# A change to a kernel

A Trainium2 kernel in raw Bass. Each change is traced through the code before it is run; then its result is given, and at the end why.

## The inputs

The reference program's inputs, by name, type and shape:

~~~text
L0_attn_x: float32 [16, 512, 256]
L0_attn_Wq: float32 [256, 256]
L0_attn_bq: float32 [256]
L0_attn_Wk: float32 [256, 256]
L0_attn_bk: float32 [256]
L0_attn_Wv: float32 [256, 256]
L0_attn_bv: float32 [256]
L0_attn_Wf: float32 [256, 256]
L0_attn_bf: float32 [256]
L0_ffn_router_w: float32 [256, 16]
L0_ffn_wg_r: float32 [16, 256, 64]
L0_ffn_wu_r: float32 [16, 256, 64]
L0_ffn_wd_r: float32 [16, 64, 256]
L0_ffn_wg_s: float32 [2, 256, 128]
L0_ffn_wu_s: float32 [2, 256, 128]
L0_ffn_wd_s: float32 [2, 128, 256]
~~~

## The kernel

This version passes the check below. Parts that the changes do not touch are left out, as marked.

~~~python
from contextlib import ExitStack
import concourse.bass as bass
from concourse import mybir
F32 = mybir.dt.float32
F32R = mybir.dt.float32r
BF16 = mybir.dt.bfloat16
F16 = mybir.dt.float16
I32 = mybir.dt.int32
ALU = mybir.AluOpType
ACT = mybir.ActivationFunctionType
X = mybir.AxisListType.X
P = 128
B, S, D = 16, 512, 256
H, HD = 16, 16
NT = S // P
ND = D // P
E = 16
ME, MS = 64, 128
NSH = 2
GH = 4
NG = H // GH
UNITS = 10
SETS = ((0, 4), (4, 8), (8, 10))
HB = P // HD
PARTS = 3
ROWS_S = 6 * HD + 3
ROWS_P = ROWS_S + 2
QB = (0, 0, 0, 1, 1, 2)
KB = (0, 1, 2, 0, 1, 0)
EPS = 1e-5
BIG = 1e30
VR = 32
VW = HD + 1
GROUPS = (((0, 6), (6, 16)), ((0, 11), (11, 16)))
RT = 256
N_BIAS = 6
N_ONES = 3
def group_of(l, b):
    for g, (b0, b1) in enumerate(GROUPS[l]):
        if b0 <= b < b1:
            return g
def group_size(l, g):
    return GROUPS[l][g][1] - GROUPS[l][g][0]
CAP = max(group_size(l, g) for l in range(2) for g in range(len(GROUPS[l]))) * S + RT
SPARE = E * CAP
ALL_GROUPS = tuple((l, g) for l in range(2) for g in range(len(GROUPS[l])))
LAST = GROUPS[1][-1][0]
def n_tiles(l, g):
    return group_size(l, g) * S * 2 // RT + E - 1
class Book:
    def __init__(self):
        self.events = {}
        self.final = False
class Signal:
    def __init__(self, ctx, nc, book, name, unit=1):
        self.sem = ctx.enter_context(nc.semaphore(name))
        self.name, self.unit, self.book = name, unit, book
        if not book.final:
            book.events[name] = {}
        self.events = book.events[name]
        self.value = 0
    def step(self, *key):
        self.value += self.unit
        if not self.book.final:
            assert key not in self.events, (self.name, key)
            self.events[key] = self.value
        assert self.events[key] == self.value, (self.name, key)
        return self.sem, self.unit
    def at(self, *key):
        return self.sem, self.events[key] if self.book.final else 1
NAMES = ("PE", "ACT", "DVE", "POOL", "SP")
NORMS = ("moments", "centre", "norm", "transpose")
LAYERED = ("logits", "route", "rank", "position", "gate", "up", "split", "down", "put", "gather", "combine")
BANKS = {"row": 3, "score": 2, "out": 1, "fill": 3}
def norm_buffer(kind, l, b):
    return 1 if kind == "att" else b % 2 if l == 0 else 0
def act_buffer(kind, l, b):
    return 0 if kind == "att" else b % 2 if l == 0 else 1
def y_buffer(l, b):
    return 1 + (b - LAST) % 4 if l == 1 and b >= LAST else 0
class Plan:
    def __init__(self):
        self.queues = {n: {} for n in NAMES}
        self.size = {}
        self.order = {n: [] for n in NAMES}
        self.before, self.bank, self.index = {}, {}, {}
        self.known = set()
    def part(self, at, engine, cost, piece, needs=(), takes=(), lag=0.2):
        name, *of = piece
        line = (name, *of[:2]) if name in NORMS else (name, of[0]) if name in LAYERED else name
        self.queues[engine].setdefault(line, []).append(
            (at, len(self.known), (piece, engine), cost, lag, needs, takes))
        self.known.add((piece, engine))
    def homes(self, kind):
        if kind.startswith("bank/"):
            return list(range(8))
        return list(range(self.size.get(kind, 1)))
    def run(self):
# ... lines 99 to 101 left out
                queue.sort(key=lambda part: part[:2])
                for part in queue:
                    for need in part[5]:
                        assert need in self.known, (part[2], need)
            heads[n] = {kind: 0 for kind in self.queues[n]}
        done, free, tenant, turn, in_use = {}, {n: 0.0 for n in NAMES}, {}, {}, {}
        now, events, self.end = 0.0, [], 0.0
        def finished(freed):
            return all(key in done and done[key][0] <= now for key in freed)
        def place(kind, who):
            if kind.startswith("bank/"):
                use = kind[5:]
                mine = in_use.setdefault(use, [])
                mine[:] = [freed for freed in mine if not finished(freed)]
                if len(mine) >= self.limit(use):
                    return None
                best = None
                for i in range(8):
                    old = tenant.get(("bank", i))
                    if old is None or finished(old[1]):
                        when = -1.0 if old is None else max(done[key][0] for key in old[1])
                        if best is None or when < best[0]:
                            best = when, i
                return None if best is None else ("bank", best[1])
            i = turn.get(kind, 0) % self.size.get(kind, 1)
            old = tenant.get((kind, i))
            return (kind, i) if old is None or finished(old[1]) else None
        while True:
            for n in NAMES:
                if free[n] > now:
                    continue
                best = None
                for kind, queue in self.queues[n].items():
                    i = heads[n][kind]
                    if i == len(queue):
                        continue
                    part = queue[i]
                    if best is not None and best[0][:2] < part[:2]:
                        continue
                    if not all(key in done and done[key][1] <= now for key in part[5]):
                        continue
                    got = []
                    for what, who, freed in part[6]:
                        home = place(what, who)
                        if home is None:
                            break
                        got.append((home, what, who, freed))
                    else:
                        best = part, kind, got
                if best is None:
                    continue
                (_, _, key, cost, lag, _, _), kind, got = best
                heads[n][kind] += 1
                self.order[n].append(key[0])
                for home, what, who, freed in got:
                    old = tenant.get(home)
                    tenant[home] = who, freed
                    if home[0] == "bank":
                        self.bank[who] = home[1]
                        in_use[what[5:]].append(freed)
                    else:
                        self.before[who] = None if old is None else old[0]
                        self.index[who] = home[1]
                        turn[what] = turn.get(what, 0) + 1
                free[n] = now + cost
# ... lines 167 to 177 left out
        assert not left, left
    def limit(self, use):
        return BANKS[use]
    def started(self, key, now, cost):
        pass
def set_of(u):
    return next(c for c, (u0, u1) in enumerate(SETS) if u0 <= u < u1)
def schedule():
# ... lines 186 to 188 left out
    def part(at, engine, cost, piece, *needs, **more):
        plan.part(at, engine, cost, piece, needs, **more)
    def bank(use, key, *freed):
        return "bank/" + use, key, freed
    def moments_and_norm(at, kind, l, b, ready):
        moments, centre, norm = ((name, kind, l, b) for name in ("moments", "centre", "norm"))
        buffer = norm_buffer(kind, l, b)
        freed = [(("transpose", kind, l, b, d), "PE") for d in range(ND)]
        if kind == "ffn":
            freed.append((("position", l, b), "POOL landed"))
        part(at, "DVE", 2.15, moments, ready, takes=[("mom_" + kind, ("mom", kind, l, b), [(norm, "ACT")])])
        part(at + 0.01, "POOL", 1.05, moments, (moments, "DVE"))
        part(at + 0.02, "DVE", 0.2, centre, (moments, "POOL"))
        part(at + 0.02, "ACT", 2.07, norm, (centre, "DVE"),
             takes=[(f"xn{buffer}", ("xn", kind, l, b), freed)])
    def transposes(at, kind, l, b, ready):
        used = [(("up", l, b, NSH - 1), "PE")] if kind == "ffn" else \
            [(("qk", b, 1, w), "PE") for w in range(2)] + [(("v", b, 1), "PE")]
        for d in range(ND):
            piece = "transpose", kind, l, b, d
            takes = [bank("fill", ("xt", kind, l, b, d), (piece, "DVE"))]
            if d == 0:
                takes.append((f"act{act_buffer(kind, l, b)}", ("act", kind, l, b), used))
            part(at, "PE", 0.6, piece, ready, takes=takes, lag=0.3)
            part(at, "ACT", 0.6, piece, (piece, "PE"))
            part(at, "DVE", 0.69, piece, (piece, "ACT"))
    def split(kind, l, b):
        return [(("transpose", kind, l, b, d), "DVE") for d in range(ND)]
# ... lines 217 to 230 left out
    def shared(at, l, b):
# ... lines 232 to 244 left out
        for half in range(2):
            down = "down", l, b, half
            part(at[4 + half], "PE", 1.65, down, *[(("split", l, b, j), "POOL") for j in range(NSH)],
                 takes=[bank("fill", ("y", l, b, half), (down, "DVE"))], lag=0.3)
            part(at[4 + half], "DVE", 0.69, down, (down, "PE"))
        part(at[6], "SP", 0.4, ("put", l, b), *[(("down", l, b, half), "DVE") for half in range(2)], lag=3.7)
    def tile(at, l, g, j, pace=1.0):
        x, weights, flip, hidden, made, put = (
            (name, l, g, j) for name in ("tile x", "tile weights", "tile transpose", "tile hidden", "tile out",
                                         "tile put"))
        sent = [(("position", l, b), "POOL") for b in range(*GROUPS[l][g])]
        part(at - 2.5, "SP", 0.8, x, (("fill", l, g), "SP"), *sent,
             takes=[("t_x", ("t_x", l, g, j), [(flip, "PE")])], lag=4.0)
        part(at - 2.5, "SP", 0.9, weights, (("table", l, g), "DVE"), (("expert weights",), "SP"),
             takes=[("t_w", ("t_w", l, g, j), [(made, "PE")])], lag=4.0)
        part(at, "PE", 0.65, flip, (x, "SP"), takes=[
            bank("fill", ("tx", l, g, j), (flip, "ACT")), ("t_xt", ("t_xt", l, g, j), [(hidden, "PE")])], lag=0.3)
        part(at, "ACT", 0.58, flip, (flip, "PE"))
        part(at + 0.6 * pace, "PE", 1.1, hidden, (flip, "ACT"), (weights, "SP"), takes=[
            bank("fill", ("tgu", l, g, j), (hidden, "DVE")), ("t_th", ("t_th", l, g, j), [(hidden, "DVE")]),
            ("t_h", ("t_h", l, g, j), [(made, "PE")])], lag=0.3)
        part(at + 0.6 * pace, "ACT", 0.38, hidden, (hidden, "PE"))
        part(at + 0.6 * pace, "DVE", 0.84, hidden, (hidden, "ACT"))
        part(at + 1.0 * pace, "PE", 1.1, made, (hidden, "DVE"), takes=[
            bank("fill", ("ty", l, g, j), (made, "ACT"))], lag=0.3)
        part(at + 1.0 * pace, "ACT", 0.6, made, (made, "PE"),
             takes=[("t_y", ("t_y", l, g, j), [(put, "SP landed")])])
        part(at + 2.0 * pace, "SP", 0.57, put, (made, "ACT"), lag=3.0)
    def gathering(at, l, b):
        g = group_of(l, b)
        made = [(("tile put", l, g, j), "SP") for j in range(n_tiles(l, g))]
        gather, combine = ("gather", l, b), ("combine", l, b)
        part(at, "DVE", 1.15, gather, (("table", l, g), "DVE"), (("position", l, b), "POOL"), *made)
        tail = y_buffer(l, b) > 0
        needs = [(("score", B - 1, NG - 1, UNITS - 1), "PE")] if tail else []
        part(at, "POOL", 9.8, gather, (gather, "DVE"), *needs, takes=[
            ("y_tail" if tail else "y_tok", ("y_tok", l, b), [(combine, "DVE")])], lag=2.5)
        if l == 0:
            part(at, "SP", 0.45, gather, (("put", 0, b), "SP"),
                 takes=[("x_att", ("x_att", b), [(("put", 1, b), "SP landed")])], lag=3.7)
        else:
            part(at, "SP", 0.45, gather, (("put", 1, b), "SP"),
                 takes=[("x_ffn", ("x_ffn", 1, b), [(("out", b), "SP landed")])], lag=3.7)
        part(at + 0.5, "DVE", 3.5, combine, (gather, "POOL"), (gather, "SP"))
# ... lines 289 to 294 left out
    part(20.4, "SP", 2.0, ("stack rows",), lag=4.0)
    def feed_forward(g, begin, step, tiles_from, pace):
        b0, b1 = GROUPS[0][g]
        scale = min(1.0, step / 8)
# ... lines 299 to 309 left out
    def sort(at, l, g):
        part(at, "DVE", 2.7, ("table", l, g), *[(("position", l, b), "DVE") for b in range(*GROUPS[l][g])])
        n = ALL_GROUPS.index((l, g))
        old = [(("fill", *ALL_GROUPS[n - 1]), "SP")] if n else []
        part(at + 0.1, "SP", 13.0, ("fill", l, g), (("table", l, g), "DVE"), *old, lag=4.0)
# ... lines 315 to 371 left out
        for m, at in ((0, 9.3), (1, 16.3)):
# ... lines 373 to 403 left out
        pace = max(1.0, (start + 16 * B - t) / n_tiles(1, g))
# ... lines 405 to 412 left out
def build(nc, book, plan, a, out):
    ctx = ExitStack()
    with ctx:
        def sb(name, shape, dt=F32):
            return ctx.enter_context(nc.sbuf_tensor(name, shape, dt))
        def signal(name, unit=1):
            return Signal(ctx, nc, book, name, unit)
        before, order, index = plan.before, plan.order, plan.index
        bank = [ctx.enter_context(nc.psum_tensor(f"bank{i}", [P, 512], F32)) for i in range(8)]
        def psum(*key):
            return bank[plan.bank[key]]
        x_store = nc.dram_tensor("x_store", (B, S, D), F32).ap()
        sorted_x = {(l, g): nc.dram_tensor(f"sorted_x{l}{g}", (SPARE + RT, D), F32).ap()
                    for l, g in ALL_GROUPS}
        sorted_y = {(l, g): nc.dram_tensor(f"sorted_y{l}{g}", (n_tiles(l, g) * RT, D), F32).ap()
                    for l, g in ALL_GROUPS}
        expert_w = nc.dram_tensor("expert_w", (E, P, ND * P + D), F32).ap()
        o_store = nc.dram_tensor("o_store", (B, NG, P, S), F32).ap()
# ... lines 431 to 447 left out
        hs_buf = [[sb(f"hs_buf{j}{c}", [P, S], F32R) for c in range(2)] for j in range(NSH)]
        p_buf = [sb(f"p_buf{c}", [P, u1 - u0, S]) for c, (u0, u1) in enumerate(SETS)]
        o_raw = sb("o_raw", [P, S])
        o_pack = sb("o_pack", [P, 2, S])
        den = sb("den", [P, S])
        t_x = [sb(f"t_x{i}", [P, 2, D]) for i in range(3)]
        t_w = [sb(f"t_w{i}", [P, ND * P + D]) for i in range(3)]
        t_xt = [sb(f"t_xt{i}", [P, ND, RT]) for i in range(2)]
        t_th = sb("t_th", [ME, RT])
        t_h = [sb(f"t_h{i}", [ME, RT]) for i in range(2)]
        t_y = [sb(f"t_y{i}", [P, 2, D]) for i in range(3)]
        stats = sb("stats", [P, NT, 6])
        mom = sb("mom", [P, 5, NT])
        mean = {k: sb(f"mean_{k}", [P, NT]) for k in ("att", "ffn")}
        var_eps = {k: sb(f"var_eps_{k}", [P, NT]) for k in ("att", "ffn")}
        rstd = {k: sb(f"rstd_{k}", [P, NT]) for k in ("att", "ffn")}
        offset = {k: sb(f"offset_{k}", [P, NT]) for k in ("att", "ffn")}
        minus_half = sb("minus_half", [P, NT])
        qk_part = [sb(f"qk_part{i}", [P, PARTS, S], BF16) for i in range(2)]
# ... lines 467 to 514 left out
        tx_out, t_tanh, ty_out = (signal(n) for n in ("tx_out", "t_tanh", "ty_out"))
# ... lines 516 to 520 left out
        th_step = signal("th_step")
# ... lines 522 to 537 left out
        def sem(name):
            return ctx.enter_context(nc.semaphore(name))
# ... lines 540 to 551 left out
        def att_dst(c, w, k):
            ap = w_attn[:, c, w, k, :]
            return ap.rearrange("p (m d h) -> p m h d", m=ND, h=HB) if w < 2 else \
                ap.rearrange("p (m h d) -> p m h d", m=ND, h=HB)
        def att_src(w, k):
            return raw_attn[:, w, k, :].rearrange("p (m h d) -> p m h d", m=ND, h=HB)
# ... lines 558 to 560 left out
        def x_of(kind, l, b):
            return x_att[b % 3] if kind == "att" or l == 1 else x_ffn[b % 2]
        def forward(h):
            return h < H // 2
        def keys(h, qt):
            return (0, P * (qt + 1)) if forward(h) else (P * qt, S)
        def tile_of(g, hh, r):
            kt = r if forward(GH * g) else NT - 1 - r
            q0, q1 = (P * kt, S) if forward(GH * g) else (0, P * (kt + 1))
            unit = (hh, GH + hh, 2 * GH + hh // 2, GH + hh)[r]
            col = (0, 0, 256 * (hh % 2), 384)[r]
            return kt, unit, col, q0, q1
        def unit_tiles(g, u):
            return [(hh, r) for hh in range(GH) for r in range(NT) if tile_of(g, hh, r)[1] == u]
        def row_col(g, hh, r):
            return tile_of(g, hh, r)[2] if forward(GH * g) or r % 2 == 0 else 0 if r == 3 else P
        def row_tile(g, hh, r):
            return NT - 1 - r if forward(GH * g) else r
        def p_of(u):
            c = set_of(u)
            return p_buf[c][:, u - SETS[c][0], :]
        block = ctx.enter_context(nc.Block())
        @block.sync
        def _(sp):
# ... lines 585 to 588 left out
            def rows(t, row):
                return t[bass.ds(row, RT), :].rearrange("(i p) d -> p i d", p=P)
            def do(name, *of):
# ... lines 592 to 601 left out
                elif name == "expert weights":
# ... lines 603 to 606 left out
                    for half in range(2):
                        sp.dma_start(expert_w[:, ME * half:ME * half + ME, ND * P:], w["wd_r"]).then_inc(staged, 16)
                elif name == "stack rows":
                    sp.dma_start(q_stack[6 * HD:ROWS_S, :, :], a["q_rows"]).then_inc(aug_in, 16)
                    sp.dma_start(k_stack[6 * HD:ROWS_P, :, :], a["k_rows"]).then_inc(aug_in, 16)
                elif name == "fill":
                    l, g = of
                    sp.wait_ge(*table_step.at(l, g, "fill"))
                    for e in range(E):
                        row = sp.value_load(fill_i[0:1, e:e + 1])
                        sp.dma_start(rows(sorted_x[l, g], row), zeros[:, :].unsqueeze(1).broadcast_to((P, 2, D))
                                     ).then_inc(*filled.step(l, g, e))
                elif name == "tile x":
                    l, g, j = of
                    i = index["t_x", l, g, j]
                    if j == 0:
                        sp.wait_ge(*table_step.at(l, g, "row"))
                        sp.wait_ge(*filled.at(l, g, E - 1))
                        if (l, g) == (0, 0):
                            sp.wait_ge(spare_in, 16 * len(ALL_GROUPS))
                        b0, b1 = GROUPS[l][g]
                        for b in range(max(b0, b1 - 2), b1):
# ... lines 629 to 632 left out
                    sp.dma_start(t_x[i][:, :, :], rows(sorted_x[l, g], row)).then_inc(*tx_in[i].step(*of))
                elif name == "tile weights":
                    l, g, j = of
                    i = index["t_w", l, g, j]
# ... lines 637 to 639 left out
                            sp.wait_ge(staged, 16 * 6)
                    if before["t_w", l, g, j]:
                        sp.wait_ge(*ty_full.at(*before["t_w", l, g, j][1:]))
                    e = sp.value_load(tile_i[l, g][j:j + 1, 0:1])
                    sp.dma_start(t_w[i][:, :], expert_w[bass.ds(e, 1)].rearrange("e p x -> p (e x)")
                                 ).then_inc(*tw_in[i].step(*of))
                elif name == "tile put":
                    l, g, j = of
                    i = index["t_y", l, g, j]
                    sp.wait_ge(*ty_out.at(*of))
                    sp.dma_start(sorted_y[l, g][RT * j:RT * j + RT].rearrange("(i p) d -> p i d", p=P),
                                 t_y[i][:, :, :]).then_inc(*ty_put[i].step(*of))
                elif name == "gather":
                    l, b = of
                    if l == 0:
                        if b >= 3:
                            sp.wait_ge(*x_put[1, b % 3].at(b - 3))
                        sp.wait_ge(*x_put[0, b % 2].at(b))
                        sp.dma_start(x_att[b % 3][:, :, :], kept[b]).then_inc(*x_got[0, b % 3].step(b))
# ... lines 659 to 704 left out
            for i, n in enumerate(("bq", "bk")):
                for m in range(ND):
                    sp.dma_start(bias_qk[:, i, m:m + 1],
                                 a["L0_attn_" + n][P * m:P * m + P].rearrange("(h d) -> d h", h=HB),
                                 allow_slow_non_contiguous=True).then_inc(bias_in, 16)
            sp.dma_start(bias_v[:, :], a["L0_attn_bv"].rearrange("(k d) -> d k", d=P),
                         allow_slow_non_contiguous=True).then_inc(bias_in, 16)
            sp.dma_start(bias_f[:, :], a["L0_attn_bf"].rearrange("(o d) -> o d", o=1)
                         .broadcast_to((P, D))).then_inc(bias_in, 16)
# ... lines 714 to 723 left out
        def _(pe):
            tenant = {}
            def take(key, freed, *freed_key):
                i = plan.bank[key]
                if i in tenant:
                    old, old_key = tenant[i]
                    pe.wait_ge(*old.at(*old_key))
                tenant[i] = freed, freed_key
                return bank[i]
            def product(dst, left, right, first, last):
                pe.matmul(dst, left(0), right(0), start=first, stop=False, skip_group_check=True)
                pe.matmul(dst, left(0), right(1), start=False, stop=False, skip_group_check=True)
                return pe.matmul(dst, left(1), right(0), start=False, stop=last, skip_group_check=True)
            def act_ready(*key):
                pe.wait_ge(*act_hi.at(*key, ND - 1))
                pe.wait_ge(*act_lo.at(*key, ND - 1))
            def token_product(ps, half, src, w):
                for i in range(2):
                    t = 2 * half + i
                    for d in range(ND):
                        ins = product(ps[:, D * i:D * i + D], lambda c: src[:, c, d, P * t:P * t + P],
                                      lambda c: w_attn[:, c, w, d, :], i == 0 and d == 0, d == ND - 1)
                return ins
            def do(piece, name, *of):
# ... lines 748 to 817 left out
                elif name == "tile transpose":
                    l, g, j = of
                    i = index["t_x", l, g, j]
                    pe.wait_ge(*tx_in[i].at(*of))
                    ps = take(("tx", *of), tx_out, *of)
                    for d in range(ND):
                        for t in range(2):
                            ins = pe.transpose(ps[:, RT * d + P * t:RT * d + P * t + P],
                                               t_x[i][:, t, P * d:P * d + P], ident32)
                    ins.then_inc(*tx_full.step(*of))
                elif name == "tile hidden":
                    l, g, j = of
                    pe.wait_ge(*tw_in[index["t_w", l, g, j]].at(*of))
                    pe.wait_ge(*tx_out.at(*of))
                    ps = take(("tgu", *of), th_step, *of, "u")
                    weights, xt = t_w[index["t_w", l, g, j]], t_xt[index["t_xt", l, g, j]]
                    for d in range(ND):
                        ins = pe.matmul(ps[:, 0:RT], weights[:, P * d:P * d + P], xt[:, d, :], start=(d == 0),
                                        stop=(d == ND - 1))
                    ins.then_inc(*tgu_full.step(*of))
                elif name == "tile out":
                    l, g, j = of
                    pe.wait_ge(*th_step.at(*of, "u"))
                    ps = take(("ty", *of), ty_out, *of)
                    weights, hidden = t_w[index["t_w", l, g, j]], t_h[index["t_h", l, g, j]]
                    for t in range(2):
                        ins = pe.matmul(ps[:, D * t:D * t + D], hidden[:, P * t:P * t + P],
                                        weights[0:ME, ND * P:ND * P + D], start=(t == 0), stop=(t == 1),
                                        skip_group_check=True)
                    ins.then_inc(*ty_full.step(*of))
                elif name == "qk":
                    b, m, w = of
                    if b == 0:
                        pe.wait_ge(*w_lo.at("attn", 3 * ND - 1))
                    act_ready("att", 0, b)
                    xt = act_t[act_buffer("att", 0, b)]
                    ps = take(piece, qk_step, *of)
                    for d in range(ND):
                        ins = product(ps[:, :], lambda c: w_attn[:, c, w, d, P * m:P * m + P],
                                      lambda c: xt[:, c, d, :], d == 0, d == ND - 1)
                    ins.then_inc(*qk_full.step(*of))
                elif name == "v":
# ... lines 860 to 862 left out
                    act_ready("att", 0, b)
                    ps = take(piece, v_out, b, half)
                    token_product(ps, half, act_t[act_buffer("att", 0, b)], 2).then_inc(*v_full.step(*of))
                elif name == "bias":
# ... lines 867 to 953 left out
        def _(act):
            def do(name, *of):
# ... lines 956 to 985 left out
                elif name == "split":
                    l, b, j = of
                    act.wait_ge(*h_step.at(*of, "u"))
                    if before["hs", *of]:
                        act.wait_ge(*y_full.at(*before["hs", *of][1:3], 1))
                    act.activation(hs_buf[j][0][:, :], h_buf[:, :], ACT.Copy).then_inc(*h_hi.step(*of))
                elif name == "norm":
                    kind, l, b = of
# ... lines 994 to 1004 left out
                elif name == "tile transpose":
# ... lines 1006 to 1009 left out
                    act.activation(t_xt[index["t_xt", l, g, j]][:, :, :].rearrange("p k t -> p (k t)"),
                                   psum("tx", *of)[:, :], ACT.Copy).then_inc(*tx_out.step(*of))
                elif name == "tile hidden":
                    act.wait_ge(*tgu_full.at(*of))
                    if before["t_th", *of]:
                        act.wait_ge(*th_step.at(*before["t_th", *of][1:], "g"))
                    act.activation(t_th[:, :], psum("tgu", *of)[0:ME, 0:RT], ACT.Tanh, scale=0.5
                                   ).then_inc(*t_tanh.step(*of))
                elif name == "tile out":
                    l, g, j = of
                    i = index["t_y", l, g, j]
                    act.wait_ge(*ty_full.at(*of))
                    if before["t_y", l, g, j]:
                        act.wait_ge(*ty_put[i].at(*before["t_y", l, g, j][1:]))
                    act.activation(t_y[i][:, :, :].rearrange("p t d -> p (t d)"), psum("ty", *of)[:, :],
                                   ACT.Copy).then_inc(*ty_out.step(*of))
                elif name == "qk":
                    b, m, w = of
                    act.wait_ge(*qk_full.at(*of))
                    if before["qk_part", b, m, w]:
                        _, old, old_m, _ = before["qk_part", b, m, w]
                        act.wait_ge(*scattered[w, old_m].at(old, 5))
                    act.activation(qk_part[w][:, 0, :], psum("qk", *of)[:, :], ACT.Identity,
                                   bias=bias_qk[:, w, m:m + 1]).then_inc(*qk_first.step(*of))
                elif name == "qk rest":
                    b, m, w = of
                    act.wait_ge(*qk_step.at(*of))
                    act.activation(qk_part[w][:, 1, :], rest[w][:, :], ACT.Copy).then_inc(*qk_second.step(*of))
                elif name == "v":
                    b, half = of
# ... lines 1040 to 1047 left out
                elif name == "score":
# ... lines 1049 to 1051 left out
                    if u == SETS[c][0] and before["p", b, g, c]:
                        act.wait_ge(*o_full.at(*before["p", b, g, c][1:]))
                    act.activation(p_of(u), psum("score", *of)[:, :], ACT.Exp).then_inc(*exp_done.step(*of))
                elif name == "o put":
                    b, g = of
# ... lines 1057 to 1064 left out
                elif name == "shift out":
# ... lines 1066 to 1073 left out
                    act.activation(shift_t[p % 2][:, :], psum("shift", b, p)[0:2 * GH * NT, 0:P // 2].bitcast(BF16),
                                   ACT.Copy).then_inc(*shift_out.step(b, p))
                    act.wait_ge(*shift_out.at(b, p))
                    act.dma_start(q_stack[ROWS_S:ROWS_P, GH * p:GH * p + GH, :], shift_t[p % 2][:, :]
# ... lines 1078 to 1085 left out
            act.wait_ge(set_done, 4)
            act.activation(w_route[:, :, 0:E], raw_route, ACT.Copy).then_inc(*w_hi.step("route"))
            for i, (what, w) in enumerate((("gate", w_gate), ("up", w_up), ("down", w_down))):
                act.activation(w[:, 0, :, :].rearrange("p k n -> p (k n)"), raw_shared[:, i, :], ACT.Copy
                               ).then_inc(*w_hi.step(what))
            for piece in order["ACT"]:
                do(*piece)
        @block.vector
        def _(dve):
            def moments(kind, l, b):
# ... lines 1096 to 1124 left out
                dve.scalar_tensor_tensor(var_eps[kind][:, :], mom[:, 3, :], 0.25, mom[:, 4, :], ALU.mult,
                                         ALU.add).then_inc(*norm_step.step(*key, "eps"))
            def centre(kind, l, b):
                dve.wait_ge(*rstd_done.at(kind, l, b))
                dve.wait_ge(*norm_step.at(kind, l, b, "mean"))
                dve.scalar_tensor_tensor(offset[kind][:, :], mean[kind][:, :], -1.0, rstd[kind][:, :], ALU.mult,
                                         ALU.mult).then_inc(*norm_step.step(kind, l, b, "offset"))
            def rest_free(*who):
                if before["rest", *who]:
                    dve.wait_ge(*qk_third.at(*before["rest", *who][2:]))
            def wide(i):
                return top[:, i, :].unsqueeze(2).broadcast_to((P, NT, E))
            def choose(l, b):
                def done(name, ins):
                    ins.then_inc(*route_step.step(l, b, name))
                    dve.wait_ge(*route_step.at(l, b, name))
# ... lines 1141 to 1143 left out
                done("sum", dve.tensor_reduce(logit[:, :, :], psum("route", l, b)[:, :]
                     .rearrange("p (t m) -> p t m", m=P)[:, :, 0:2 * E]
                     .rearrange("p t (c e) -> p t e c", e=E), X, ALU.add))
# ... lines 1147 to 1156 left out
                done("one2", dve.tensor_tensor(two, pick, wide(1), ALU.is_equal))
                dve.tensor_tensor(both[:, :, :], one, two, ALU.add).then_inc(*route_step.step(l, b, "both"))
            def shares(l, b):
                def done(name, ins):
                    ins.then_inc(*route_step.step(l, b, name))
                    dve.wait_ge(*route_step.at(l, b, name))
# ... lines 1163 to 1168 left out
                dve.scalar_tensor_tensor(share[:, b], e_top[:, :, :], 0.25,
                                         top[:, 7, :].unsqueeze(1).broadcast_to((P, 2, NT)),
                                         ALU.mult, ALU.mult).then_inc(*route_step.step(l, b, "share"))
            def place(l, b):
                def done(name, ins):
                    ins.then_inc(*place_step.step(l, b, name))
                    dve.wait_ge(*place_step.at(l, b, name))
                g = group_of(l, b)
                n = b - GROUPS[l][g][0]
                old = base[l, g, n % 2][:, :] if n else region
                ps = psum("rank", l, b)
                dve.wait_ge(*rank_full.at(l, b))
                if n:
                    dve.wait_ge(*place_step.at(l, b - 1, "base"))
                done("rank", dve.tensor_tensor(ranked[:, :, :], ps[:, 0:NT * E].rearrange("p (t e) -> p t e", e=E),
                                               old.unsqueeze(1).broadcast_to((P, NT, E)), ALU.add))
                dve.tensor_tensor(base[l, g, (n + 1) % 2][:, :], ps[:, NT * E:NT * E + E], old, ALU.add
                                  ).then_inc(*place_step.step(l, b, "base"))
                for k in range(2):
                    done(("mine", k), dve.tensor_tensor(placed[:, k], chosen[:, k], ranked[:, :, :], ALU.mult))
                with nc.allow_low_precision(reason="a sum of one whole number and zeros"):
                    dve.tensor_reduce(position[:, b], placed[:, :, :, :], X, ALU.add
                                      ).then_inc(*place_step.step(l, b, "position"))
            def table(l, g):
                def done(name, ins):
                    ins.then_inc(*table_step.step(l, g, name))
                    dve.wait_ge(*table_step.at(l, g, name))
# ... lines 1196 to 1201 left out
                done("fill", dve.tensor_copy(fill_i[:, :], now))
# ... lines 1203 to 1217 left out
                def done(name, ins):
                    ins.then_inc(*find_step.step(l, b, name))
                    dve.wait_ge(*find_step.at(l, b, name))
# ... lines 1221 to 1231 left out
                dve.tensor_tensor(at, at, beyond_rows[:, :], ALU.subtract).then_inc(*find_step.step(l, b, "at"))
# ... lines 1233 to 1250 left out
            def do(name, *of):
# ... lines 1252 to 1271 left out
                elif name == "gate":
# ... lines 1273 to 1276 left out
                    dve.scalar_tensor_tensor(h_buf[:, :], th_buf[:, :], 1.0, psum("gate", *of)[:, :], ALU.add,
                                             ALU.mult).then_inc(*h_step.step(*of, "g"))
                elif name == "up":
                    dve.wait_ge(*h_step.at(*of, "g"))
                    dve.wait_ge(*up_full.at(*of))
                    dve.tensor_tensor(h_buf[:, :], psum("up", *of)[:, :], h_buf[:, :], ALU.mult
                                      ).then_inc(*h_step.step(*of, "u"))
                elif name == "down":
# ... lines 1285 to 1287 left out
                    x = x_of("ffn", l, b)[:, at, :]
                    dve.scalar_tensor_tensor(x, psum("y", *of)[:, :].rearrange("p (t d) -> p t d", d=D), 0.25, x,
                                             ALU.mult, ALU.add).then_inc(*x_new.step("ffn", *of))
                elif name == "tile hidden":
                    l, g, j = of
                    i = index["t_h", l, g, j]
                    dve.wait_ge(*t_tanh.at(*of))
                    if before["t_h", *of]:
                        dve.wait_ge(*ty_full.at(*before["t_h", *of][1:]))
                    ps = psum("tgu", *of)
                    dve.scalar_tensor_tensor(t_h[i][:, :], t_th[:, :], 1.0, ps[0:ME, 0:RT], ALU.add, ALU.mult
                                             ).then_inc(*th_step.step(*of, "g"))
                    dve.wait_ge(*th_step.at(*of, "g"))
                    dve.tensor_tensor(t_h[i][:, :], ps[ME:P, 0:RT], t_h[i][:, :], ALU.mult
                                      ).then_inc(*th_step.step(*of, "u"))
                elif name == "combine":
                    l, b = of
                    x = x_of("att" if l == 0 else "ffn", 0, b)
                    y = tail_y[y_buffer(l, b)]
                    dve.wait_ge(*x_got[l, b % (3 - l)].at(b))
                    dve.wait_ge(*gathered[y_buffer(l, b)].at(l, b, 2 * NT - 1))
                    dve.wait_ge(*route_step.at(l, b, "share"))
                    for k in range(2):
                        for t in range(NT):
                            if k:
                                dve.wait_ge(*combined.at(l, b, t))
                            dve.scalar_tensor_tensor(x[:, t, :], y[:, k, t, :], share[:, b, k, t:t + 1], x[:, t, :],
                                                     ALU.mult, ALU.add).then_inc(*combined.step(l, b, NT * k + t))
                elif name == "qk":
                    b, m, w = of
                    dve.wait_ge(*qk_first.at(*of))
                    rest_free("qk", *of)
                    dve.scalar_tensor_tensor(rest[w][:, :], psum("qk", *of)[:, :], bias_qk[:, w, m:m + 1],
                                             qk_part[w][:, 0, :], ALU.add, ALU.subtract
                                             ).then_inc(*qk_step.step(*of))
                elif name == "bias":
                    dve.wait_ge(*bias_full.at())
                    dve.tensor_tensor(bias_f[:, :], psum("bias")[:, 0:D], bias_f[:, :], ALU.add
                                      ).then_inc(*bias_step.step("sum"))
                elif name == "row":
                    maximum(*of)
# ... lines 1329 to 1378 left out
            for i, (what, w) in enumerate((("gate", w_gate), ("up", w_up), ("down", w_down))):
                dve.wait_ge(*w_hi.at(what))
                dve.tensor_tensor(w[:, 1, :, :].rearrange("p k n -> p (k n)"), raw_shared[:, i, :],
                                  w[:, 0, :, :].rearrange("p k n -> p (k n)").bitcast(F32), ALU.subtract
                                  ).then_inc(*w_lo.step(what))
            for piece in order["DVE"]:
                do(*piece)
        @block.gpsimd
        def _(pool):
            def do(name, *of):
# ... lines 1389 to 1403 left out
                elif name == "gather":
# ... lines 1405 to 1407 left out
                    if b == GROUPS[l][g][0]:
                        n = n_tiles(l, g)
                        for j in range(n - 3, n):
                            pool.wait_ge(*ty_put[index["t_y", l, g, j]].at(l, g, j))
                    if before["y_tok", l, b]:
                        pool.wait_ge(*combined.at(*before["y_tok", l, b][1:], 2 * NT - 1))
# ... lines 1414 to 1429 left out
                elif name == "bias":
                    b, = of
                    if b == 0:
                        pool.wait_ge(*bias_step.at("sum"))
                    pool.wait_ge(*normal.at("att", 0, b, NT - 1))
                    x = x_att[b % 3]
# ... lines 1436 to 1469 left out
_INS = ["L0_attn_x", "L0_attn_Wq", "L0_attn_bq", "L0_attn_Wk", "L0_attn_bk", "L0_attn_Wv", "L0_attn_bv",
        "L0_attn_Wf", "L0_attn_bf", "L0_ffn_router_w", "L0_ffn_wg_r", "L0_ffn_wu_r", "L0_ffn_wd_r",
        "L0_ffn_wg_s", "L0_ffn_wu_s", "L0_ffn_wd_s"]
def constants():
# ... lines 1474 to 1476 left out
    rev = np.tile(np.arange(E, 0, -1, dtype=np.float32), NT)
# ... lines 1478 to 1490 left out
    for _ in range(PARTS):
# ... lines 1492 to 1498 left out
def kernel(**inputs):
# ... lines 1500 to 1506 left out
    for final in (False, True):
        book.final = final
        nc = _bacc.Bacc("TRN2", target_bir_lowering=False, num_devices=1)
        aps = {n: nc.dram_tensor(f"in_{n}", v.shape, _mybir.dt.from_np(v.dtype), kind="ExternalInput").ap()
               for n, v in arrays.items()}
        out = nc.dram_tensor("out_0_dram", (B, S, D), F32, kind="ExternalOutput").ap()
# ... lines 1513 to 1516 left out
~~~

## The check

Each version is built for the chip and then run in the instruction-level simulator with its race detector on. The run must end, and the outputs must be finite and agree with the reference within bounds. A version can fail by a data race, a semaphore race, a deadlock, NaN or inf, wrong values, a read of memory that it has not written, or a refusal by the build. The simulator fills memory that was never written with NaN and refuses most reads of bytes that still belong to an earlier tile.

## Change 1, to the kernel above

~~~diff
--- before.py
+++ after.py
@@ -264,10 +264,10 @@
             bank("fill", ("tgu", l, g, j), (hidden, "DVE")), ("t_th", ("t_th", l, g, j), [(hidden, "DVE")]),
             ("t_h", ("t_h", l, g, j), [(made, "PE")])], lag=0.3)
         part(at + 0.6 * pace, "ACT", 0.38, hidden, (hidden, "PE"))
-        part(at + 0.6 * pace, "DVE", 0.84, hidden, (hidden, "ACT"))
-        part(at + 1.0 * pace, "PE", 1.1, made, (hidden, "DVE"), takes=[
-            bank("fill", ("ty", l, g, j), (made, "ACT"))], lag=0.3)
-        part(at + 1.0 * pace, "ACT", 0.6, made, (made, "PE"),
+        part(at + 0.6 * pace, "DVE", 0.98, hidden, (hidden, "ACT"))
+        part(at + 1.0 * pace, "PE", 0.65, made, (hidden, "DVE"), takes=[
+            bank("fill", ("ty", l, g, j, t), (made, "ACT")) for t in range(2)], lag=0.3)
+        part(at + 1.0 * pace, "ACT", 0.8, made, (made, "PE"),
              takes=[("t_y", ("t_y", l, g, j), [(put, "SP landed")])])
         part(at + 2.0 * pace, "SP", 0.57, put, (made, "ACT"), lag=3.0)
     def gathering(at, l, b):
@@ -454,7 +454,8 @@
         t_w = [sb(f"t_w{i}", [P, ND * P + D]) for i in range(3)]
         t_xt = [sb(f"t_xt{i}", [P, ND, RT]) for i in range(2)]
         t_th = sb("t_th", [ME, RT])
-        t_h = [sb(f"t_h{i}", [ME, RT]) for i in range(2)]
+        t_g = sb("t_g", [ME, RT])
+        t_h = [sb(f"t_h{i}", [P, RT // 2]) for i in range(2)]
         t_y = [sb(f"t_y{i}", [P, 2, D]) for i in range(3)]
         stats = sb("stats", [P, NT, 6])
         mom = sb("mom", [P, 5, NT])
@@ -646,7 +647,7 @@
                 elif name == "tile put":
                     l, g, j = of
                     i = index["t_y", l, g, j]
-                    sp.wait_ge(*ty_out.at(*of))
+                    sp.wait_ge(*ty_out.at(*of, 1))
                     sp.dma_start(sorted_y[l, g][RT * j:RT * j + RT].rearrange("(i p) d -> p i d", p=P),
                                  t_y[i][:, :, :]).then_inc(*ty_put[i].step(*of))
                 elif name == "gather":
@@ -829,7 +830,7 @@
                     l, g, j = of
                     pe.wait_ge(*tw_in[index["t_w", l, g, j]].at(*of))
                     pe.wait_ge(*tx_out.at(*of))
-                    ps = take(("tgu", *of), th_step, *of, "u")
+                    ps = take(("tgu", *of), th_step, *of, "u", 1)
                     weights, xt = t_w[index["t_w", l, g, j]], t_xt[index["t_xt", l, g, j]]
                     for d in range(ND):
                         ins = pe.matmul(ps[:, 0:RT], weights[:, P * d:P * d + P], xt[:, d, :], start=(d == 0),
@@ -837,13 +838,13 @@
                     ins.then_inc(*tgu_full.step(*of))
                 elif name == "tile out":
                     l, g, j = of
-                    pe.wait_ge(*th_step.at(*of, "u"))
-                    ps = take(("ty", *of), ty_out, *of)
+                    pe.wait_ge(*th_step.at(*of, "u", 1))
                     weights, hidden = t_w[index["t_w", l, g, j]], t_h[index["t_h", l, g, j]]
+                    halves = [take(("ty", *of, t), ty_out, *of, t) for t in range(2)]
                     for t in range(2):
-                        ins = pe.matmul(ps[:, D * t:D * t + D], hidden[:, P * t:P * t + P],
-                                        weights[0:ME, ND * P:ND * P + D], start=(t == 0), stop=(t == 1),
-                                        skip_group_check=True)
+                        at = slice(ME * t, ME * t + ME)
+                        ins = pe.matmul(halves[t][:, 0:D], hidden[at, :], weights[at, ND * P:ND * P + D],
+                                        start=True, stop=True)
                     ins.then_inc(*ty_full.step(*of))
                 elif name == "qk":
                     b, m, w = of
@@ -1021,8 +1022,9 @@
                     act.wait_ge(*ty_full.at(*of))
                     if before["t_y", l, g, j]:
                         act.wait_ge(*ty_put[i].at(*before["t_y", l, g, j][1:]))
-                    act.activation(t_y[i][:, :, :].rearrange("p t d -> p (t d)"), psum("ty", *of)[:, :],
-                                   ACT.Copy).then_inc(*ty_out.step(*of))
+                    for t in range(2):
+                        act.activation(t_y[i][:, t, :], psum("ty", *of, t)[:, 0:D], ACT.Copy
+                                       ).then_inc(*ty_out.step(*of, t))
                 elif name == "qk":
                     b, m, w = of
                     act.wait_ge(*qk_full.at(*of))
@@ -1295,11 +1297,15 @@
                     if before["t_h", *of]:
                         dve.wait_ge(*ty_full.at(*before["t_h", *of][1:]))
                     ps = psum("tgu", *of)
-                    dve.scalar_tensor_tensor(t_h[i][:, :], t_th[:, :], 1.0, ps[0:ME, 0:RT], ALU.add, ALU.mult
+                    if before["t_th", *of]:
+                        dve.wait_ge(*th_step.at(*before["t_th", *of][1:], "u", 1))
+                    dve.scalar_tensor_tensor(t_g[:, :], t_th[:, :], 1.0, ps[0:ME, 0:RT], ALU.add, ALU.mult
                                              ).then_inc(*th_step.step(*of, "g"))
                     dve.wait_ge(*th_step.at(*of, "g"))
-                    dve.tensor_tensor(t_h[i][:, :], ps[ME:P, 0:RT], t_h[i][:, :], ALU.mult
-                                      ).then_inc(*th_step.step(*of, "u"))
+                    for t in range(2):
+                        at = slice(P * t, P * t + P)
+                        dve.tensor_tensor(t_h[i][ME * t:ME * t + ME, :], ps[ME:P, at], t_g[:, at], ALU.mult
+                                          ).then_inc(*th_step.step(*of, "u", t))
                 elif name == "combine":
                     l, b = of
                     x = x_of("att" if l == 0 else "ffn", 0, b)
~~~

### Trace

Step 1. The hunks in order.
- `schedule`/`tile`: costs change. The part for `made` on PE now takes two banks, `bank("fill", ("ty", l, g, j, t), (made, "ACT")) for t in range(2)`, where it took one.
- Buffers: a new `t_g` of [64, 256]; `t_h` goes from [64, 256] to [128, 128], two slots.
- SP `tile put`: waits for `ty_out` with key `(*of, 1)`.
- PE `tile hidden`: the bank tenant is released by `th_step` key `(*of, "u", 1)`.
- PE `tile out`: waits on `"u", 1`, calls `take` twice, and runs two K=64 matmuls on partitions 0..63 and 64..127, each into columns 0..255 of its own `halves[t]`.
- ACT `tile out`: two copies, each incrementing `ty_out` with key `(*of, t)`.
- DVE `tile hidden`: a wait on the previous tile's `"u", 1`, the gate product into `t_g`, then two products into the halves of `t_h[i]`.

Step 2. Space. `t_g` adds 256 * 4 = 1024 bytes per partition. Each `t_h` falls from 1024 to 512 bytes, so two save 1024. The net is 0 bytes.

Step 3. Weights on partitions 64..127. Does anything write `weights[64:128, 256:512]`? The staging loop is `for half in range(2): sp.dma_start(expert_w[:, ME * half:ME * half + ME, ND * P:], w["wd_r"])`, so rows 0..63 and rows 64..127 both receive the down weights. The load into `t_w[i][:, :]` covers all 128 partitions. This closes; the operand pair `hidden[at, :]` and `weights[at, ...]` starts at the same partition, 0 or 64.

Step 4. DVE products. For t = 0: `ps[64:128, 0:128]` times `t_g[0:64, 0:128]` into `t_h[i][0:64, :]`. For t = 1: columns 128..255 into `t_h[i][64:128, :]`. Shapes are [64, 128] throughout. The Trainium skill's vector page makes a hang candidate only of an instruction with two SBUF tensor inputs in different quadrants; here one input is PSUM and one SBUF. Its PSUM page allows at most one PSUM tensor input, which holds.

Is `t_g` read before it lands? `dve.wait_ge(*th_step.at(*of, "g"))` stands between the write and both reads. Is `t_g` overwritten too early by the next tile? `dve.wait_ge(*th_step.at(*before["t_th", *of][1:], "u", 1))` precedes the write. `t_th` is read only by the "g" instruction, and ACT waits on that key. `t_h[i]` is rewritten after `ty_full` of its former tenant. All close.

Step 5. Counts on `th_step`. Three increments per tile: "g", ("u", 0), ("u", 1). For tile 0 these are 1, 2, 3; for tile 1, 4, 5, 6. PE waits for 3, then 6, each of which needs all increments up to that one. On `ty_out` there are two per tile: 1 and 2 for the first, 3 and 4 for the second. SP waits for 2, then 4. Both closed for the printed readers. The left-out lines 1006 to 1009 on ACT may hold another reader, and are not guessed at.

Step 6. Which banks do the two takes get? The question is whether the planner sees the first claim when it makes the second. In `run`:
`got = []`, `for what, who, freed in part[6]: home = place(what, who)`, `got.append((home, what, who, freed))`.
`place` for a bank kind looks through `for i in range(8)` at `old = tenant.get(("bank", i))` and returns the free bank with the smallest `when`, the lowest number on a tie. It reads `tenant` and `in_use`; it has no access to `got`. It changes only `mine[:]`, by dropping finished entries.

`tenant[home] = who, freed` is executed only later, in `for home, what, who, freed in got:`, once the part has been selected. So between the two calls of `place` neither `tenant`, `now` nor `done` changes.

First tile, by hand: suppose banks 2 and 5 are free, with `when` 30.1 and 28.4. The call for ("ty", 0, 0, 0, 0) returns ("bank", 5). The call for ("ty", 0, 0, 0, 1) meets the same table and returns ("bank", 5) again. The limit test, `len(mine) >= self.limit(use)` with limit 3, also gives the same result both times, because `in_use` is appended to only in the later loop. Then `self.bank[who] = home[1]` records 5 under both keys.

The same holds for a middle tile and for the last: the two calls always have identical inputs, as the kind is "bank/fill" for both and `who` is not used in the bank branch. `run` is partly left out, but the selection loop, `place` and the commit loop are printed.

Step 7. What the builder emits for that plan. In `take`: `i = plan.bank[key]`, then `if i in tenant: old, old_key = tenant[i]; pe.wait_ge(*old.at(*old_key))`, then `tenant[i] = freed, freed_key`.

First trip, `of` = (l, g, j) of the first tile, i = 5:
- `take(("ty", *of, 0), ty_out, *of, 0)` waits for the former tenant of bank 5, if any, and sets `tenant[5] = ty_out, (*of, 0)`.
- `take(("ty", *of, 1), ty_out, *of, 1)` finds i = 5 in `tenant`, with the entry made a moment earlier, and emits `pe.wait_ge(ty_out, value of (*of, 0))`. In the final pass that value is 1 for the first tile executed.

Both takes are in the list `halves`, ahead of the matmuls.

Step 8. Can that wait be met? `ty_out` reaches 1 only through ACT's `.then_inc(*ty_out.step(*of, t))` with t = 0. ACT issues that after `act.wait_ge(*ty_full.at(*of))`. `ty_full` for this tile is raised by `ins.then_inc(*ty_full.step(*of))`, on the second matmul, which follows the wait on PE's in-order instruction stream. PE waits for ACT and ACT waits for PE on the same tile. No other printed line raises `ty_out`.

Could an earlier value satisfy it? For the first tile the semaphore starts at 0 and the wait asks 1. For the second tile it would ask 3 with only 2 present. No schedule escapes.

Step 9. Does the builder stop this sooner? In the dry pass `at` returns 1 without a lookup, and the key (*of, 0) is recorded by ACT's `step`, so the final pass finds it. The asserts in `step` see unique keys. Nothing printed checks for cycles among these waits, so the hang would come at run time.

Step 10. Remaining places. Had the banks differed, the two row tiles would write separate banks, which the Trainium skill's PSUM page requires of concurrent row tiles. Matmuls complete in program order by its tensor page, so the single `ty_full` increment on the second one would cover both. Each half is 256 fp32 columns, 1 KiB of a 2 KiB bank. The sharing of one bank would also be a row-tile conflict and an overwrite, but the wait in Step 7 stands before both matmuls, so those are never reached.

Step 11. Weighing. One certain fault: the planner gives both halves one bank, and PE then waits for the evacuation of a half that it has not yet computed. It is met at the first expert tile, on every schedule. The data path of the change otherwise traces clean. The forecast is a deadlock at PE's second `take` in the first "tile out".

Verdict before the run: it deadlocks (chance of passing: 3 in 100).

### Result

The version deadlocked.

~~~text
DeadlockException: Deadlock detected!
simulate(): machine quiescent with 18 timeline(s) still parked — deadlock:
  Core 0: PE waits for ACT, ACT waits for PE.
  Core 0: PE is stuck at I-5527 (Matmult, kernel.py:846): ty_out (Sem132) is 0 and must be >= 1. ACT I-18248 (Activation, kernel.py:1026) would add 1, but ACT is stuck at it; 375 more instructions would add to it.
  Core 0: ACT is stuck at I-18248 (Activation, kernel.py:1026): ty_full (Sem117) is 0 and must be >= 1. PE I-5528 (Matmult, kernel.py:846) would add 1, but comes 1 instruction after I-5527, where PE is stuck; 187 more instructions would add to it.
  Core 0: PL is stuck at I-31705 (TensorTensor, kernel.py:1434): h_hi (Sem122) is 13 and must be >= 14. ACT 
~~~

## Trying a fix

Steps 6 to 8 found this. PE's stuck I-5527 wants `ty_out` >= 1, the first tile's half-0 copy; ACT's I-18248 wants `ty_full` >= 1, due from I-5528 one instruction later. The PL line, cut after "ACT", is likely downstream. `place` must see the part's earlier claims.

~~~diff
--- before.py
+++ after.py
@@ -109,13 +109,15 @@
         def finished(freed):
             return all(key in done and done[key][0] <= now for key in freed)
-        def place(kind, who):
+        def place(kind, who, claimed=()):
             if kind.startswith("bank/"):
                 use = kind[5:]
                 mine = in_use.setdefault(use, [])
                 mine[:] = [freed for freed in mine if not finished(freed)]
-                if len(mine) >= self.limit(use):
+                if len(mine) + sum(claim[1] == kind for claim in claimed) >= self.limit(use):
                     return None
                 best = None
                 for i in range(8):
+                    if any(claim[0] == ("bank", i) for claim in claimed):
+                        continue
                     old = tenant.get(("bank", i))
                     if old is None or finished(old[1]):
@@ -143,5 +145,5 @@
                     got = []
                     for what, who, freed in part[6]:
-                        home = place(what, who)
+                        home = place(what, who, got)
                         if home is None:
                             break
~~~

The second claim now skips the first one's bank and counts it against the limit of 3, so each PE wait names an earlier tenant and the row tiles write separate banks. SBUF size and semaphore counts stay. The risks are a plan in which two fill banks are rarely free together, a reordered plan that meets a left-out wait, and a first run of the K=64 matmuls at partition 64. Printed releases look independent of the blocked part, so passing is likely. Chance of passing: 79 in 100.

The patched version passed the check.

The run confirms that the build, the plan and the K=64 matmuls pass the check once the halves have different banks; the patched version was not run on a chip. The patch cures the fault and keeps the whole change. The part now starts only with two banks free. The limit term was not run alone. The non-bank branch of `place` still ignores `claimed`, but no printed part takes one such kind twice.

## Why change 1 failed

The deciding rule is in the code: in one engine's stream, a wait must not precede the instruction that its own release depends on. In "tile out", where both takes stand before the matmuls, `take` keeps that rule only if a bank's stored tenant belongs to an earlier part. `place` was the same in the passing kernel; there the `made` part took one bank, so the commit loop recorded its claim before the next bank was chosen. A chip would hang on the same semaphores (not run).

The trace in hindsight. Step 6 decided it, by showing that nothing that decides the answer of `place` changes between its two calls; Steps 7 and 8 also hold. The result settles Step 9's forecast: the build let the cycle through and the simulator stopped. Step 5 left open a possible reader in left-out ACT lines; the patched version passed with those lines untouched. It also lacks the conflict of Step 10, one bank shared by two row tiles, because its banks differ.

To carry over. When a planned step begins to take two homes of one kind, check that the allocator counts the first before choosing the second, and that the emitted wait for the second cannot name the step's own release.
